# A change to a kernel

A Trainium2 kernel in raw Bass. Each change is traced through the code before it is run; then its result is given, and at the end why.

## The inputs

The reference program's inputs, by name, type and shape:

~~~text
x: float32 [1250, 512]
src: int32 [41250]
dst: int32 [41250]
L0_gnn_W1_l: float32 [512, 512]
L0_gnn_b1: float32 [512]
L0_gnn_W1_r: float32 [512, 512]
L0_gnn_W2_l: float32 [512, 512]
L0_gnn_b2: float32 [512]
L0_gnn_W2_r: float32 [512, 512]
L0_ffn_router_w1: float32 [128, 512]
L0_ffn_router_b1: float32 [128]
L0_ffn_router_w2: float32 [8, 128]
L0_ffn_router_b2: float32 [8]
L0_ffn_norm_s_w: float32 [512]
L0_ffn_norm_s_b: float32 [512]
L0_ffn_norm_t_w: float32 [512]
L0_ffn_norm_t_b: float32 [512]
L0_ffn_sp_in_w: float32 [4, 1536, 512]
L0_ffn_sp_in_b: float32 [4, 1536]
L0_ffn_sp_out_w: float32 [4, 512, 512]
L0_ffn_sp_out_b: float32 [4, 512]
L0_ffn_tq_w: float32 [4, 512, 512]
L0_ffn_tq_b: float32 [4, 512]
L0_ffn_tk_w: float32 [4, 512, 512]
L0_ffn_tk_b: float32 [4, 512]
L0_ffn_tv_w: float32 [4, 512, 512]
L0_ffn_tv_b: float32 [4, 512]
L0_ffn_tp_w: float32 [4, 512, 512]
L0_ffn_tp_b: float32 [4, 512]
L0_ffn_cross_in_w: float32 [1536, 512]
L0_ffn_cross_in_b: float32 [1536]
L0_ffn_cross_out_w: float32 [512, 512]
L0_ffn_cross_out_b: float32 [512]
L0_ffn_norm_mlp_w: float32 [512]
L0_ffn_norm_mlp_b: float32 [512]
L0_ffn_mlp_w1: float32 [2048, 512]
L0_ffn_mlp_b1: float32 [2048]
L0_ffn_mlp_w2: float32 [512, 2048]
L0_ffn_mlp_b2: float32 [512]
~~~

## The kernel

This version passes the check below. Parts that the changes do not touch are left out, as marked.

~~~python
from collections import namedtuple
from contextlib import ExitStack
import concourse.bass as bass
from concourse import mybir
F32 = mybir.dt.float32
F32R = mybir.dt.float32r
BF16 = mybir.dt.bfloat16
I32 = mybir.dt.int32
ALU = mybir.AluOpType
ACT = mybir.ActivationFunctionType
AX = mybir.AxisListType
ds = bass.ds
T, D, H, HD, NEXP = 1250, 512, 8, 64, 4
P = 125
NT = T // P
KC = D // 128
# ... lines 17 to 19 left out
EG = 4
# ... lines 21 to 24 left out
TA = T + WD
# ... lines 26 to 37 left out
UNIT = {n: 4 * i for i, n in enumerate(ORDER)}
# ... lines 39 to 48 left out
def Sems(make, prefix, names):
    names = names.split()
    return namedtuple(prefix, names)(*[make(f"{prefix}_{n}") for n in names])
class Chain:
    def __init__(self, eng, sem, base=0):
        self.eng, self.sem, self.base, self.n = eng, sem, base, 0
    def __call__(self, ins):
        self.n += 1
        ins.then_inc(self.sem, 1)
        self.eng.wait_ge(self.sem, self.base + self.n)
class Attn:
    def __init__(self, turn, causal):
        self.turn, self.causal = turn, causal
        self.S = NT // 2 if causal else NT
# ... lines 63 to 70 left out
        full, half = H * NT, H * NT // 2
# ... lines 72 to 149 left out
def gnn_ffn_program(nc, x, src, dst, weights, qkv_bias, out_bias, row_bias, ln_cols, mlp_b1,
                    router_w1, router_w2, router_b1, router_b2, out):
    with ExitStack() as ctx:
        def sb(name, shape, dt=F32):
            return ctx.enter_context(nc.sbuf_tensor(name, shape, dt))
        def sem(name):
            return ctx.enter_context(nc.semaphore(name))
        F = sb("F", [128, 22872])
        R = sb("R", [128, 22740], F32R)
        w_raw = sb("w_raw", [128, 2, 512])
        w_hi = sb("w_hi", [128, 4, 512], F32R)
        w_lo = sb("w_lo", [128, 4, 512], F32R)
        TB = sb("TB", [128, 3, 512])
        brow = sb("brow", [128, 512])
        ident = sb("ident", [128, 128])
        ones = sb("ones", [128, HD])
# ... lines 166 to 171 left out
        stats = sb("stats", [128, 2, 6])
        mv = sb("mv", [128, 2, 2])
        sd = sb("sd", [128, 2, 2])
        mr1 = sb("mr1", [128, NT, 2])
        rcnt = sb("rcnt", [128, NT, 1])
        rt = sb("rt", [128, 48])
        cntm = rt[:, 40:42]
        eps_t = sb("eps_t", [128, 1])
# ... lines 180 to 182 left out
        ps = ctx.enter_context(nc.psum_tensor("ps", [128, 8, BANK], F32))
# ... lines 184 to 189 left out
        AT = F[:, 0:NT * TA].rearrange("p (h d) -> p h d", h=NT)
        RW = rows(F[:, 12700:17820])
# ... lines 192 to 218 left out
        def zview(off, r, g, c):
            return (F[0:P, z_base + off:z_base + off + r * g * c // 2].bitcast(BF16)
# ... lines 221 to 223 left out
        sq_lo = zview(RING * EG * (WK + 128) // 2, 2, EA, 128)
        QK = F[:, 0:10000].rearrange("p (j m t) -> p j m t", j=2, m=KC)
        V = rows(F[:, 10000:15120])
        XR = cols(F[:, 10000:15000])
        PW = F[:, 15120:17872].rearrange("p (b t) -> p b t", b=2)
        PB = PW[:, :, 0:T]
# ... lines 230 to 238 stand in the diff
        comb = [TB[0:HD, b, 0:504] for b in range(2)]
        X0 = (cols(R[:, 0:5000]), cols(R[:, 5000:10000]))
        X1 = (cols(R[:, 10000:15000]), cols(R[:, 15000:20000]))
        Y = (rows(R[:, 10000:15120]), rows(R[:, 15120:20240]))
        AS = [[R[0:P, 20240 + 1250 * p + 625 * h:20240 + 1250 * p + 625 * h + 625]
               .rearrange("p (c d) -> p c d", c=5) for h in range(2)] for p in range(2)]
# ... lines 245 to 250 left out
        K_CUTS = [slice(lo, min(lo + 314, T)) for lo in range(0, T, 314)]
# ... lines 252 to 270 left out
        x1_d = nc.dram_tensor("x1_d", [NT, P, D], F32, kind="Internal").ap()
        zt_d = nc.dram_tensor("zt_d", [128, KC, T], F32, kind="Internal").ap()
        xt_d = nc.dram_tensor("xt_d", [128, KC, T], F32, kind="Internal").ap()
        qc_d = nc.dram_tensor("qc_d", [128, KC, T], F32, kind="Internal").ap()
        def passes(eng):
            widest = eng.value_load(flags[0:1, 1:2], min_val=0, max_val=T - 1)
# ... lines 277 to 283 stand in the diff
        ln1 = Sems(sem, "h", "nrm tr ev lk")
        sp = {n: Sems(sem, "cut_" + n, names) for n, names in
              dict(x="hi lo", h="hi lo", s="val hi lo", os="hi lo", t="val hi lo st0 st1", ot="hi lo", oc="hi lo",
                   m="hi lo").items()}
        pj = {n: Sems(sem, "prod_" + n, names) for n, names in
              dict(g="ps a v", qk="a", v="ps v", u="a v t", uc="ps v", m1="a v t", m2="ps a v").items()}
        A = Sems(sem, "att", "qin0 qin1 cut scores negmax exp tr hi lo pv inv ihi ilo bc bot post norm lk")
        KS_, KT_, KC_ = Attn(0, False), Attn(1, True), Attn(2, False)
        KT_.after(KS_)
        KC_.after(KT_)
        ag = [Sems(sem, f"agg{n}", "hi lo pe cnt dv") for n in range(2)]
        e = Sems(sem, "edge", "in_ lk tr mm mmd mmi base flags ev")
        key_ready, lo_sq, lo_ready, oh_used, at_zero, at_added = (
# ... lines 297 to 308 stand in the diff
            hi, lo = (v.rearrange("p i (b d) -> p i b d", b=2) for v in views)
            value = rinv.rearrange("p (b i) -> p i b", b=2)[:, i0:i1, :].unsqueeze(3).to_broadcast([P, i1 - i0, 2, HD])
            return hi, lo, value
        block = ctx.enter_context(nc.Block())
        @block.sync
        def _(eng):
            def load_units(unit, count, dram):
                for j in range(count):
                    if not isinstance(unit, int) or unit + j >= 2:
                        eng.wait_ge(w_split, 2 * (unit + j) - 2)
                    eng.dma_start(w_raw[:, j % 2, :], weights[ds(dram + j, 1), :, :].rearrange("a p c -> p (a c)")
                                  ).then_inc(w_in[j % 2], 16)
            def load_row(n, row):
# ... lines 322 to 333 stand in the diff
                        if hp:
                            eng.wait_ge(A.scores, K.super((2 * hp + b - 1) * K.S - 1))
                        for half in range(2):
                            for j, t in ((0, QSL), (1, KS)):
                                eng.dma_start(t[b][64 * half:64 * half + 64, :].bitcast(F32),
# ... lines 339 to 346 left out
            eng.dma_start(rt[:, 0:1], router_b1).then_inc(small_in, 16)
            eng.dma_start(rt[0:1, 8:16], router_b2).then_inc(small_in, 16)
            eng.wait_ge(e.mm, 2)
            eng.dma_start(mm_d.rearrange("m (q j) -> q m j", j=EJ), mm2.rearrange("q (m j) -> q m j", m=2)
                          ).then_inc(e.mmd, 16)
            eng.wait_ge(e.mmd, 16)
            for m in range(2):
                eng.dma_start(dbc[:, m, 0:EC], mm_d[m:m + 1, :].to_broadcast([P, EC])).then_inc(e.mmi, 16)
# ... lines 355 to 368 stand in the diff
            e_t = eng.value_load(idx_i[0:1, 1:2], min_val=0, max_val=NEXP - 1)
            eng.dma_start(bcol[:], qkv_bias[ds(e_s, 1), :, :].rearrange("a p c -> p (a c)")).then_inc(bcol_in[0], 16)
            eng.dma_start(ocol[:], out_bias[ds(e_s, 1), :, :].rearrange("a p c -> p (a c)")).then_inc(ocol_in[0], 16)
            load_row(2, e_s + ROWB["vs"])
            load_units(UNIT["qs"] + 2, 2, e_s * 16 + (S0 + 2))
            eng.dma_start(zt_d, ZT).then_inc(zt_st, 16)
            load_units(UNIT["ks"], 8, e_s * 16 + (S0 + 4))
            eng.wait_ge(pj["qk"].a, 8)
            eng.wait_ge(zt_st, 16)
            load_heads(KS_)
            load_units(UNIT["us"], 4, e_s * 16 + (S0 + 12))
# ... lines 380 to 382 left out
            eng.wait_ge(sp["os"].lo, KC)
            eng.wait_ge(zt_st, 16)
            eng.dma_start(ZT, zt_d).then_inc(zt_in, 16)
# ... lines 386 to 389 left out
            for k in range(KC):
                eng.wait_ge(sp["t"].val, k + 1)
                eng.dma_start(xt_d[:, k, :], PB[:, k % 2, :]).then_inc((sp["t"].st0, sp["t"].st1)[k % 2], 16)
            for m in range(4):
                eng.wait_ge(pj["qk"].a, 9 + m)
                eng.dma_start(qc_d[:, m, :], QK[:, 0, m, :]).then_inc(qc_st, 16)
# ... lines 396 to 402 left out
            eng.wait_ge(sp["t"].st0, 32)
            eng.wait_ge(sp["t"].st1, 32)
            eng.dma_start(XR, xt_d).then_inc(xr_in, 16)
            eng.dma_start(bcol[:], qkv_bias[2 * NEXP, :, :]).then_inc(bcol_in[3], 16)
            load_row(4, ROWB["vc"])
            eng.wait_ge(qc_st, 16 * 4)
            eng.dma_start(QK[:, 0, :, :], qc_d).then_inc(qc_in, 16)
            load_units(UNIT["kc"], 8, C0 + 4)
            eng.wait_ge(pj["qk"].a, 24)
            eng.wait_ge(qc_in, 16)
# ... lines 413 to 419 stand in the diff
                load_units(q * 8 + UNIT["mlp"], 4, q * 4 + M0)
                load_units(q * 8 + (UNIT["mlp"] + 4), 4, q * 4 + (M0 + 16))
            for i in range(NT):
                eng.wait_ge(fin, i + 1)
                eng.dma_start(out[i, :, :], ACC[0:P, i, :]).then_inc(out_st, 16)
            eng.wait_ge(out_st, 16 * NT)
        @block.gpsimd
        def _(eng):
            eng.memset(ident[:], 0.0).then_inc(const_ok, 1)
            eng.memset(ones[:], 1.0).then_inc(const_ok, 1)
            eng.memset(ones_r[:].bitcast(F32), 1.0).then_inc(const_ok, 1)
            eng.memset(eps_t[:], EPS).then_inc(const_ok, 1)
# ... lines 432 to 440 left out
            eng.memset(dbc[:, 0, EC:EP], float(T)).then_inc(const_ok, 1)
            eng.memset(dbc[:, 1, EC:EP], -1.0).then_inc(const_ok, 1)
            eng.memset(F[0:P, 5120:NT * TA], 0.0).then_inc(at_zero, 1)
            def hi_part(to, a):
                return eng.tensor_tensor(to, a, zero[0:to.shape[0], :].to_broadcast(list(to.shape)), ALU.add)
            def cut_unit(u, s):
# ... lines 447 to 450 left out
                else:
                    eng.wait_ge(w_in[s % 2], (u - s % 2) * 8 + 16)
                    eng.sem_inc(held, 1)
                    eng.wait_ge(w_used, u - 3)
                    eng.sem_inc(held, 1)
                hi_part(w_hi[:, s, :], w_raw[:, s % 2, :]).then_inc(w_split, 1)
                eng.wait_ge(w_split, 2 * u + 1)
                eng.tensor_tensor(w_lo[:, s, :], w_raw[:, s % 2, :], w_hi[:, s, :].bitcast(F32), ALU.subtract
                                  ).then_inc(w_split, 1)
            def cut_units(unit, end):
                for u in range(unit, end):
                    cut_unit(u, u % 4)
            def spread(K, hp):
# ... lines 464 to 467 left out
                for part in range(2):
                    hi, lo, value = inverse_part(K, part)
                    eng.tensor_tensor(hi, value, zero[0:P, :].unsqueeze(2).unsqueeze(3).to_broadcast(list(hi.shape)),
                                      ALU.add).then_inc(A.ihi, 1)
                    eng.wait_ge(A.ihi, 2 * q + part + 1)
                    eng.tensor_tensor(lo, value, hi.bitcast(F32), ALU.subtract).then_inc(A.ilo, 1)
            def unit_r():
                eng.wait_ge(x1_st, 16 * NT)
                hi_part(ident_r[:, 0:P], ident[0:P, 0:P]).then_inc(unit_ok, 1)
                eng.tensor_tensor(ident_r[:, P:P + 1], zero[0:P, :], zero[0:P, :], ALU.add).then_inc(unit_ok, 1)
                eng.wait_ge(ln2.tr, NT + 2)
                eng.memset(mask, 0.0).then_inc(mask_ok, 1)
                eng.wait_ge(mask_ok, 1)
                eng.affine_select(out=mask[:, 1:P + 1], in_=mask[:, 1:P + 1], compare_op=ALU.is_ge, fill=-1e30, base=0,
                                  pattern=[[-1, P]], channel_multiplier=1).then_inc(mask_ok, 1)
                eng.wait_ge(mask_ok, 2)
                hi_part(mask_r, mask).then_inc(mask_ok, 1)
# ... lines 485 to 491 stand in the diff
                                      ).then_inc(y_norm, 1)
                    eng.wait_ge(y_norm, i + 1)
                    eng.tensor_tensor(y, y, brow[0:P, :], ALU.add).then_inc(y_ready, 1)
                eng.wait_ge(y_ready, NT)
                eng.sem_inc(row_free, 1)
            def ahead(K):
                return 1 if K.causal else 2
            def cut_heads(K):
                for hp in range(H // 2):
                    for b in range(2):
                        n0 = K.cuts0 + 26 * hp + 13 * b
                        eng.wait_ge((A.qin0, A.qin1)[b], K.qin0 + 64 * hp + 64)
                        eng.sem_inc(held, 1)
                        hi_part(QSH[b], QSL[b].bitcast(F32)).then_inc(A.cut, 1)
                        eng.wait_ge(A.cut, n0 + 1)
                        eng.sem_inc(held, 1)
                        for part, sl in enumerate(K_CUTS):
                            keys, top_ = KS[b][64:128, sl], KT[64:128, 0:sl.stop - sl.start]
                            eng.tensor_tensor(top_, keys.bitcast(F32), zero[64:128, :].to_broadcast(list(top_.shape)),
                                              ALU.add).then_inc(A.cut, 1)
# ... lines 512 to 515 left out
                            eng.sem_inc(held, 1)
# ... lines 517 to 523 left out
                        eng.sem_inc(held, 1)
                        eng.wait_ge(pj["v"].v, NT * (K.turn + 1))
# ... lines 526 to 528 left out
                        eng.sem_inc(held, 1)
                        eng.tensor_tensor(VS[b][:, :, 64:128], vh, VS[b][:, :, 0:64].bitcast(F32), ALU.subtract
                                          ).then_inc(A.cut, 1)
                    if hp:
                        if hp == 1:
                            eng.wait_ge(w_used, UNIT[("us", "ut", "uc")[K.turn]])
                        spread(K, hp - 1)
                u = UNIT[("us", "ut", "uc")[K.turn]]
                cut_units(u, u + ahead(K))
                if K.turn == 2:
                    residual_rows()
                eng.wait_ge(A.bc, 3 * (K.pairs0 + H // 2))
            eng.wait_ge(const_ok, 12)
# ... lines 542 to 548 stand in the diff
            cut_heads(KT_)
            cut_units(UNIT["ut"] + ahead(KT_), UNIT["uc"])
            cut_heads(KC_)
            cut_units(UNIT["uc"] + ahead(KC_), UNIT["mlp"])
            for i in range(NT):
                tk = slice(P * i, P * i + P)
                eng.wait_ge(ln3.ev, i + 3)
                eng.tensor_tensor(X0[0][:, :, tk], ZT[:, :, tk], zero[:, :].unsqueeze(2).to_broadcast([128, KC, P]),
                                  ALU.add).then_inc(sp["m"].hi, 1)
            with eng.Fori(0, 2 * NQ) as q:
# ... lines 559 to 561 left out
        def _(eng):
# ... lines 563 to 566 left out
            def turn(L, b, i, source=None):
                eng.wait_ge(L.nrm, i + 1)
                eng.wait_ge(L.ev, i + 1)
                t = 2 if L is ln2 else b
                for k in range(KC):
                    a = TB[0:P, t, 128 * k:128 * k + 128] if source is None else source[:, 128 * k:128 * k + 128]
                    ins = eng.transpose(ps[:, 6 + b, P * k:P * k + P], a, ident[0:P, 0:P])
                ins.then_inc(L.tr, 1)
            def product_cols(J, unit, X, free, n0=0, k_ready=None, k0=0, last=None, rows=None):
                for m in range(4):
                    eng.wait_ge(w_split, 2 * (unit + m) + 2)
# ... lines 578 to 597 left out
            def product_part(J, i, k, unit, X, free, n0=0, ready=None, k0=0):
# ... lines 599 to 601 left out
                if i == 0:
                    eng.wait_ge(w_split, 2 * (unit + k) + 2)
# ... lines 604 to 617 left out
            def product_rows(J, unit, X, free, n0=0, ready=None, k0=0, again=False, evicted=None):
                for lo, hi in BLOCKS:
                    for k in range(KC):
                        if lo == 0:
                            eng.wait_ge(w_split, 2 * (unit + k) + 2)
# ... lines 623 to 639 left out
                eng.sem_inc(w_used, 1)
# ... lines 641 to 662 left out
            def aggregate(layer, nlo):
                L, A = (ln1, ln2)[layer], ag[layer]
                def sums(i, b):
                    eng.wait_ge(A.dv, i + 1)
                    to, cnt = ps[0:P, b, :], ps[0:P, 2 + b, 0:2]
                    def chunk_hi(h, c):
                        k = 5 * h + c
                        eng.matmul(to, AS[0][h][:, c, :], Y[0][0:P, k, :], start=(k == 0), stop=False)
                        ins = eng.matmul(to, AS[0][h][:, c, :], Y[1][0:P, k, :], start=False, stop=(k == NT - 1))
                        if layer == 0:
                            ins = eng.matmul(cnt, AS[0][h][:, c, :], ones_r[0:P, :], start=(k == 0), stop=(k == NT - 1))
                        return ins
                    for h in range(2):
                        eng.wait_ge(A.hi, 2 * i + h + 1)
                        chunk_hi(h, 0)
                        with eng.If(nlo > 0):
                            eng.wait_ge(A.lo, 2 * i + h + 1)
                            for c in range(5):
                                eng.matmul(to, AS[1][h][:, c, :], Y[0][0:P, 5 * h + c, :], start=False, stop=False)
                                if layer == 0:
                                    eng.matmul(cnt, AS[1][h][:, c, :], ones_r[0:P, :], start=False, stop=False)
# ... lines 684 to 694 stand in the diff
                    sums(2 * i2 + 1, 1)
                    finish(2 * i2, 0)
                    sums(2 * i2 + 2, 0)
                    finish(2 * i2 + 1, 1)
                sums(NT - 1, 1)
                finish(NT - 2, 0)
                finish(NT - 1, 1)
            def scores(K, n):
# ... lines 703 to 707 left out
                for i, first, blocks, _ in K.parts(n):
# ... lines 709 to 713 left out
                    while at < end:
# ... lines 715 to 725 left out
                        if diagonal:
                            d = max(at, d0)
                            col = d - d0 + 1 - odd
# ... lines 729 to 732 left out
            def turn_probs(K, n):
                eng.wait_ge(A.exp, K.super(n))
                for bank, (j0, count) in enumerate(K.spans):
# ... lines 736 to 738 left out
                    ins.then_inc(A.tr, 1)
# ... lines 740 to 768 left out
            def attend(K):
                if K.causal:
                    eng.wait_ge(unit_ok, 1)
                    eng.wait_ge(mask_ok, 3)
# ... lines 773 to 804 left out
            ins.then_inc(e.tr, 1)
            for i in range(NT):
                turn(ln0, i % 2, i, XA[0:P, i, :])
            for g in range(NG):
                group(g)
                i, k = g // KC, g % KC
                if i < NT:
                    product_part(pj["g"], i, k, UNIT["g1l"], X0, pj["g"].v, ready=sp["x"].lo)
                elif i < 2 * NT:
                    product_part(pj["g"], i - NT, k, UNIT["g1r"], X0, pj["g"].v, n0=NT)
            eng.wait_ge(e.flags, 2)
            nlo = eng.value_load(flags[0:1, 0:1], min_val=0, max_val=1)
            far_groups(passes(eng))
            aggregate(0, nlo)
            product_rows(pj["g"], UNIT["g2l"], X0, pj["g"].v, n0=2 * NT, ready=sp["h"].lo)
# ... lines 820 to 831 stand in the diff
            for k in range(KC):
                ins = eng.matmul(ps[:, 5, 8:9], w1r[:, 128 * k:128 * k + 128], rt[:, 1 + k:2 + k],
                                 start=(k == 0), stop=(k == KC - 1))
            ins.then_inc(r.h, 1)
            eng.wait_ge(r.he, 1)
            eng.matmul(ps[0:1, 5, 16:24], rt[:, 5:6], w2r, start=True, stop=True).then_inc(r.l, 1)
            product_cols(pj["qk"], UNIT["qs"], X0, pj["qk"].a, n0=0, k_ready=sp["s"].lo)
# ... lines 839 to 842 left out
            product_cols(pj["u"], UNIT["us"], X0, pj["u"].v, k_ready=sp["os"].lo)
# ... lines 844 to 856 left out
            for i in range(NT + 2):
                if i < NT:
                    product_tile(pj["uc"], i, UNIT["uc"], X1, pj["uc"].v, ready=sp["oc"].lo)
                if i >= 2:
                    j = i - 2
                    eng.wait_ge(ln3.nrm, j + 1)
                    eng.wait_ge(ln3.ev, j + 1)
# ... lines 864 to 866 left out
                    ins.then_inc(ln3.tr, 1)
            def mlp(q):
                u = 8 * q + UNIT["mlp"]
                if isinstance(q, int):
                    eng.wait_ge(sp["m"].lo, NT)
# ... lines 872 to 879 left out
        def _(eng):
            eng.wait_ge(const_ok, 5)
            def deviation(L, b, n):
                eng.wait_ge(L.var, n + 1)
                eng.activation(sd[0:P, b, 0:1], mv[0:P, b, 1:2], ACT.Sqrt, bias=eps_t[0:P, :]).then_inc(L.std, 1)
            def cols_out(L, b, i, func=ACT.Copy):
                eng.wait_ge(L.tr, i + 3)
                eng.activation(ZT[:, :, ds(i * P, P)],
                               ps[:, 6 + b, 0:KC * P].rearrange("p (k t) -> p k t", k=KC), func).then_inc(L.ev, 1)
            def cut_hi(S, get, X, affine):
                for k in range(KC):
                    if affine:
                        eng.wait_ge(S.val, k + 1)
                    eng.activation(X[0][:, k, :], get(k), ACT.Copy).then_inc(S.hi, 1)
            def bias_cols(J, unit, dst_, bias, scale, n0=0):
                for m in range(4):
                    eng.wait_ge(w_used, unit + m + 1)
                    eng.activation(dst_[:, m, :], flat(m % 2)[:, 0:T], ACT.Identity, bias=bias[:, m:m + 1],
                                   scale=scale).then_inc(J.a, 1)
            def attend(K):
                def exponentials(n):
                    eng.wait_ge(A.negmax, K.super(n))
                    if n >= 2:
                        eng.wait_ge(A.tr, K.bank(n - 2, 2))
                    h = n // K.S
                    for part, (i, at, blocks, first) in enumerate(K.parts(n)):
                        u = NT * (h % 2) + i
                        ins = eng.activation(PW[0:P, n % 2, P * first:P * first + P * blocks],
                                             flat(n % 2)[0:P, at:at + P * blocks], ACT.Exp,
                                             bias=ngm[0:P, 2 * (n % 2) + part:2 * (n % 2) + part + 1],
                                             accum_out=rsum[:, h // 2 % 2, u:u + 1])
                    ins.then_inc(A.exp, 1)
                def probs_hi(n):
# ... lines 913 to 915 left out
                    for bank, part, lo, hi in K.runs[n % K.S]:
                        j0 = K.spans[bank][0]
                        eng.wait_ge(A.tr, K.bank(n, bank))
                        eng.activation(probs_run(K, n, 0, part, lo, hi),
                                       ps[0:P, 3 * (n % 2) + bank, P * (lo - j0):P * (hi - j0)]
                                       .rearrange("p (c t) -> p c t", c=hi - lo), ACT.Copy).then_inc(A.hi, 1)
                def bottom(m):
# ... lines 923 to 926 left out
                    eng.activation(comb[m % 2][:, 0:w], ps[64:128, pair_bank(m), 0:w], ACT.Copy).then_inc(A.bot, 1)
                exponentials(0)
                for n in range(K.N + 2):
# ... lines 930 to 935 left out
                    if n == K.ends:
# ... lines 937 to 939 left out
                        for part in range(2):
                            hi, _, value = inverse_part(K, part)
                            eng.activation(hi, value, ACT.Copy).then_inc(A.ihi, 1)
            eng.wait_ge(e.tr, 1)
            for bank, t in ((4, loT), (5, keyT)):
                eng.activation(t[:, 0:EC].rearrange("p (q j) -> p j q", j=EJ),
                               ps[0:P, bank, 0:EC].rearrange("p (j q) -> p j q", j=EJ), ACT.Copy).then_inc(e.ev, 1)
# ... lines 947 to 951 left out
            eng.wait_ge(ln0.ev, NT + 2)
            cut_hi(sp["x"], lambda k: ZT[:, k, :], X0, False)
            def rows_hi(J, n0, first_i=0, end_i=NT, at=bank_of):
                for i in range(first_i, end_i):
                    eng.wait_ge(J.ps, n0 + i + 1)
                    eng.activation(Y[0][0:P, i, :], ps[0:P, at(i), :], ACT.Copy).then_inc(J.a, 1)
            def aggregate(layer):
                A, L = ag[layer], (ln1, ln2)[layer]
                def stage(i):
                    for h in range(2):
                        eng.wait_ge(A.pe, 2 * i + h + 1)
# ... lines 963 to 984 stand in the diff
                    eng.wait_ge(lo_ready, g - 1)
                for c in range(EA):
                    ins = eng.activation(sq_lo[:, g % 2, c, :], iota_b[:, 0:128], ACT.Square,
                                         bias=loT[:, EG * g + c:EG * g + c + 1])
                ins.then_inc(lo_sq, 1)
            def one_hots(g):
# ... lines 991 to 993 left out
                eng.activation(oh_lo[:, g % RING, 0:EA, :].rearrange("p g c -> p (g c)"),
                               sq_lo[:, g % 2, :, :].rearrange("p g c -> p (g c)"), ACT.Relu,
                               bias=ones[0:P, 0:1], scale=-1.0).then_inc(lo_ready, 1)
            eng.wait_ge(const_ok, 12)
            eng.wait_ge(sp["x"].lo, KC)
# ... lines 999 to 1006 left out
            eng.wait_ge(at_added, NG)
            eng.wait_ge(at_done, 1)
            aggregate(0)
            eng.wait_ge(ln1.ev, NT + 2)
            cut_hi(sp["h"], lambda k: ZT[:, k, :], X0, False)
# ... lines 1012 to 1021 stand in the diff
            cut_hi(sp["s"], lambda k: PB[:, k % 2, :], X0, True)
            eng.wait_ge(biasq, 1)
            bias_cols(pj["qk"], UNIT["qs"], QK[:, 0], bcol_q, SCALE)
            bias_cols(pj["qk"], UNIT["ks"], QK[:, 1], bcol[:, 4:8], 1.0)
            attend(KS_)
# ... lines 1027 to 1029 left out
            def out_hi(J, n0, X=X0):
                for m in range(4):
                    eng.wait_ge(J.v, n0 + m + 1)
                    eng.activation(X[0][:, m, :], PB[:, m % 2, :], ACT.Copy).then_inc(J.a, 1)
# ... lines 1034 to 1036 left out
            eng.wait_ge(biasq, 2)
            bias_cols(pj["qk"], UNIT["qc"], QK[:, 0], bcol_q, SCALE)
            eng.wait_ge(biasq, 3)
            eng.wait_ge(qc_st, 16 * 4)
# ... lines 1041 to 1049 left out
            for i in range(NT + 2):
                if i < NT:
                    eng.wait_ge(ln3.var, i + 1)
                    eng.activation(sd[0:P, i % 2, 0:1], mv[0:P, i % 2, 1:2], ACT.Sqrt, bias=eps_t[0:P, :]
                                   ).then_inc(ln3.std, 1)
                if i >= 2:
                    j = i - 2
                    eng.wait_ge(ln3.tr, j + 3)
# ... lines 1058 to 1060 left out
                    ins.then_inc(ln3.ev, 1)
            def mlp(q):
                for m in range(4):
                    eng.wait_ge(w_used, 8 * q + (UNIT["mlp"] + m + 1))
                    if not isinstance(q, int) or 4 * q + m >= 2:
                        eng.wait_ge(pj["m1"].t, 4 * q + m - 1)
                    b1 = b1col[:, m:m + 1] if isinstance(q, int) else b1col[:, ds(4 * q + m, 1)]
                    eng.activation(PB[:, m % 2, :], flat(m % 2)[:, 0:T], ACT.Gelu, bias=b1).then_inc(pj["m1"].a, 1)
# ... lines 1069 to 1072 left out
        def _(eng):
            for s, n in ((ln0.tr, 2), (ln0.ev, 2), (ln1.tr, 2), (ln1.ev, 2), (ln2.tr, 2), (ln2.ev, 2), (ln3.tr, 2),
                         (ln3.ev, 2), (ag[0].pe, 2), (ag[0].dv, 2), (ag[1].pe, 2), (ag[1].dv, 2)):
                eng.sem_inc(s, n)
            link = Chain(eng, e.lk)
            eng.wait_ge(e.in_, 32)
            eng.tensor_copy(s_f, s_i).then_inc(e.lk, 1)
            eng.tensor_copy(d_f, d_i).then_inc(e.lk, 1)
            link.n = 2
            eng.wait_ge(e.lk, 2)
# ... lines 1083 to 1091 left out
            def stat(L, b, source, c):
                eng.sem_inc(held, 1)
                c(eng.bn_stats(stats[0:P, b, :], source))
                eng.sem_inc(held, 1)
                eng.bn_aggr(mv[0:P, b, :], stats[0:P, b, :]).then_inc(L.var, 1)
            c = Chain(eng, ln0.lk)
            for i in range(NT + 1):
# ... lines 1099 to 1103 left out
                if i:
# ... lines 1105 to 1107 left out
                    eng.tensor_scalar(XA[0:P, i - 1, :], XA[0:P, i - 1, :], mv[0:P, b, 0:1], sd[0:P, b, 1:2],
                                      ALU.subtract, ALU.mult).then_inc(ln0.nrm, 1)
            eng.wait_ge(const_ok, 12)
            eng.wait_ge(e.mmi, 32)
            eng.wait_ge(e.ev, 2)
# ... lines 1113 to 1119 left out
            for u in range(2):
                eng.tensor_scalar(lo_b[:, :, :, u], lo4[:, :, EA:EG], -1.0, None, ALU.mult).then_inc(e.base, 1)
                eng.tensor_scalar(key_b[:, :, :, u], key4, 1.0, None, ALU.mult).then_inc(e.base, 1)
            eng.tensor_scalar(first_d, lowest[0:1, :], 1.0, None, ALU.mult).then_inc(e.base, 1)
# ... lines 1124 to 1127 left out
            eng.tensor_scalar(flags[:, 0:1], top[:, 0:1], 1.0, None, ALU.mult).then_inc(e.flags, 1)
            eng.tensor_scalar(flags[:, 1:2], top[:, 1:2], 1.0, None, ALU.mult).then_inc(e.flags, 1)
            def cut_lo(S, get, X):
                for k in range(KC):
                    eng.wait_ge(S.hi, k + 1)
                    eng.tensor_tensor(X[1][:, k, :], get(k), X[0][:, k, :].bitcast(F32), ALU.subtract).then_inc(S.lo, 1)
            def cut_affine(S, w, b, X, stored=False):
                for k in range(KC):
# ... lines 1136 to 1139 left out
                    eng.tensor_scalar(PB[:, k % 2, :], ZT[:, k, :], lncol[:, w, k:k + 1], lncol[:, b, k:k + 1],
                                      ALU.mult, ALU.add).then_inc(S.val, 1)
# ... lines 1142 to 1148 left out
            eng.wait_ge(ln0.ev, NT + 2)
# ... lines 1150 to 1155 left out
            def row_bias(J, dst_, n0, i, at=bank_of):
                eng.wait_ge(J.ps, n0 + i + 1)
                eng.tensor_tensor(dst_[0:P, i, :], ps[0:P, at(i), :], brow[0:P, :], ALU.add).then_inc(J.v, 1)
            def rows_bias(J, dst_, n0, row):
                eng.wait_ge(row_in, 16 * row)
# ... lines 1161 to 1163 left out
                eng.sem_inc(row_free, 1)
            def aggregate(layer, nlo):
                A, L = ag[layer], (ln1, ln2)[layer]
                def stage_lo(i):
                    with eng.If(nlo > 0):
                        for h in range(2):
                            eng.wait_ge(A.hi, 2 * i + h + 1)
# ... lines 1171 to 1209 stand in the diff
                        stage_lo(2 * i2 + b + 1)
                        finish(2 * i2 + b, b)
                stage_lo(NT - 1)
                finish(NT - 2, 0)
                finish(NT - 1, 1)
            def one_hots(g):
# ... lines 1216 to 1234 left out
            def far_groups(extra):
# ... lines 1236 to 1238 left out
                with eng.If(extra > 0):
                    with eng.Fori(0, extra):
                        n = eng.snap(links)
                        eng.tensor_scalar(keyT, keyT, float(WK), None, ALU.subtract).then_inc(far.lk, 1)
                        eng.wait_ge(far.lk, n + 1)
                        eng.tensor_scalar(lowest, lowest, float(WD), float(T), ALU.add, ALU.min).then_inc(far.lk, 1)
                        eng.wait_ge(far.lk, n + 2)
                        eng.tensor_scalar(first_d, lowest[0:1, :], 1.0, None, ALU.mult).then_inc(far.lk, 1)
                        eng.wait_ge(far.lk, n + 3)
# ... lines 1248 to 1263 left out
                eng.sem_inc(at_done, 1)
            eng.wait_ge(e.base, 5)
            eng.wait_ge(sp["x"].lo, KC)
# ... lines 1267 to 1304 left out
            def attend(K):
# ... lines 1306 to 1312 left out
                def probs_lo(n):
                    for bank, part, lo, hi in K.runs[n % K.S]:
                        j0 = K.spans[bank][0]
                        eng.wait_ge(A.hi, K.run(n, bank))
                        eng.tensor_tensor(probs_run(K, n, 1, part, lo, hi),
                                          ps[0:P, 3 * (n % 2) + bank, P * (lo - j0):P * (hi - j0)]
                                          .rearrange("p (c t) -> p c t", c=hi - lo),
                                          probs_run(K, n, 0, part, lo, hi).bitcast(F32), ALU.subtract).then_inc(A.lo, 1)
# ... lines 1321 to 1334 left out
                def inverses(pair):
# ... lines 1336 to 1339 left out
                    eng.reciprocal(rinv, rsum[:, pair % 2, :]).then_inc(A.inv, 1)
                def inverses_lo(pair):
                    for part in range(2):
                        eng.wait_ge(A.ihi, 2 * (K.pairs0 + pair) + part + 1)
                        hi, lo, value = inverse_part(K, part)
                        eng.tensor_tensor(lo, value, hi.bitcast(F32), ALU.subtract).then_inc(A.ilo, 1)
                def normalise(pair, j, bank):
# ... lines 1347 to 1352 left out
                    eng.tensor_tensor(o, by, o, ALU.mult).then_inc(A.norm, 1)
# ... lines 1354 to 1370 left out
            def out_val(J, unit, n0, residual=False, X=X0):
                for m in range(4):
                    eng.wait_ge(w_used, unit + m + 1)
                    if residual:
                        ins = eng.scalar_tensor_tensor(out=PB[:, m % 2, :], in0=flat(m % 2)[:, 0:T],
                                                       scalar=ocol[:, m:m + 1], in1=XR[:, m, :], op0=ALU.add, op1=ALU.add)
                    else:
                        ins = eng.tensor_scalar(PB[:, m % 2, :], flat(m % 2)[:, 0:T], ocol[:, m:m + 1], None, ALU.add)
                    ins.then_inc(J.v, 1)
                    eng.wait_ge(J.a, n0 + m + 1)
                    eng.tensor_tensor(X[1][:, m, :], PB[:, m % 2, :], X[0][:, m, :].bitcast(F32), ALU.subtract
                                      ).then_inc(J.t, 1)
            eng.wait_ge(small_in, 64)
            eng.wait_ge(r.h, 1)
            cut_affine(sp["s"], 0, 1, X0)
            scaled_bias(1, bcol_in[0])
            rows_bias(pj["v"], V, 0 * NT, 3)
            link = Chain(eng, A.lk)
            attend(KS_)
            cut_lo(sp["os"], lambda k: ZT[:, k, :], X0)
            eng.wait_ge(ocol_in[0], 16)
            out_val(pj["u"], UNIT["us"], 0, X=X1)
            scaled_bias(2, bcol_in[1])
            eng.wait_ge(zt_in, 16)
            eng.wait_ge(pj["u"].t, 4)
            cut_affine(sp["t"], 2, 3, X0, stored=True)
# ... lines 1397 to 1401 left out
            eng.wait_ge(xr_in, 16)
# ... lines 1403 to 1406 left out
            J = pj["uc"]
            c = Chain(eng, ln3.lk)
            def attended(i):
# ... lines 1410 to 1412 left out
                eng.tensor_tensor(y, ps[0:P, 6 + i % 2, :], y, ALU.add).then_inc(J.v, 1)
                eng.wait_ge(J.v, i + 1)
                stat(ln3, i % 2, y, c)
            def normed(i):
                b = i % 2
                eng.wait_ge(ln3.std, i + 1)
                c(eng.reciprocal(sd[0:P, b, 1:2], sd[0:P, b, 0:1]))
                eng.wait_ge(ln3.tr, i + 1)
                eng.tensor_scalar(TB[0:P, b, :], YL[0:P, i, :], mv[0:P, b, 0:1], sd[0:P, b, 1:2],
                                  ALU.subtract, ALU.mult).then_inc(ln3.nrm, 1)
            def lo_tile(i):
                tk = slice(P * i, P * i + P)
                eng.wait_ge(sp["m"].hi, i + 1)
                eng.tensor_tensor(X0[1][:, :, tk], ZT[:, :, tk], X0[0][:, :, tk].bitcast(F32), ALU.subtract
                                  ).then_inc(sp["m"].lo, 1)
# ... lines 1428 to 1434 left out
            for i in range(NT):
                if i == NT - 1:
                    eng.wait_ge(acc_ok, 1)
                eng.tensor_tensor(ACC[0:P, i, :], YL[0:P, i, :], XL[0:P, i, :], ALU.add).then_inc(acc_ok, 1)
            eng.wait_ge(acc_ok, NT)
            eng.wait_ge(row_in, 16 * 7)
            for i in range(NT):
                eng.tensor_tensor(ACC[0:P, i, :], ACC[0:P, i, :], brow[0:P, :], ALU.add).then_inc(pj["m2"].a, 1)
# ... lines 1443 to 1528 left out
~~~

## The check

Each version is built for the chip and then run in the instruction-level simulator with its race detector on. The run must end, and the outputs must be finite and agree with the reference within bounds. A version can fail by a data race, a semaphore race, a deadlock, NaN or inf, wrong values, a read of memory that it has not written, or a refusal by the build. The simulator fills memory that was never written with NaN and refuses most reads of bytes that still belong to an earlier tile.

## Change 1, to the kernel above

~~~diff
--- before.py
+++ after.py
@@ -230,9 +230,10 @@
         ACC = rows(F[:, 0:5120])
         XL = rows(F[:, 4880:10000])
         YL = V
-        w1r = F[:, 15120:15632]
-        w2r = F[:, 15632:15640]
-        prow = F[0:1, 15700:16212]
+        w1r = w_raw[:, 0, :]
+        w2r = F[:, 17820:17828]
+        y_sum = brow[0:P, :]
+        x_again = [F[0:P, 17872 + 512 * i:18384 + 512 * i] for i in range(NT - 1)] + [TB[0:P, 0, :]]
         rsum = TB[0:P, 2, 0:4 * NT].rearrange("p (a n) -> p a n", a=2)
         rinv = TB[0:P, 2, 4 * NT:6 * NT]
         ngm = TB[0:P, 2, 64:68]
@@ -277,7 +278,7 @@
             return eng.snap((widest * 205) >> 12)
         const_ok, small_in, w_split, w_used = (sem(n) for n in ("const_ok", "small_in", "w_split", "w_used"))
         w_in = [sem("w_in0"), sem("w_in1")]
-        ln_names = "src0 src1 var std nrm tr ev lk"
+        ln_names = "var std nrm tr ev lk"
         ln0, ln2, ln3 = (Sems(sem, n, ln_names) for n in ("lnx", "lnz", "lnm"))
         y_norm, y_ready = sem("y_norm"), sem("y_ready")
         x_in = [sem(f"x_in{i}") for i in range(3)]
@@ -297,12 +298,12 @@
             sem(n) for n in ("key_ready", "lo_sq", "lo_ready", "oh_used", "at_zero", "at_added"))
         far = Sems(sem, "far", "lk ready used added")
         at_done = sem("at_done")
-        r = Sems(sem, "router", "in_ sums row tr col h he l i lk")
+        r = Sems(sem, "router", "in_ sums tr col h he l i lk")
         bcol_in = [sem(f"bcol_in{i}") for i in range(4)]
         ocol_in = [sem(f"ocol_in{i}") for i in range(2)]
-        row_in, row_free, xr_in, qc_st, qc_in, zt_in, x1_st, fin, out_st, biasq, mask_ok, ysum, zt_st, held = (
+        row_in, row_free, xr_in, qc_st, qc_in, zt_in, x1_st, fin, out_st, biasq, mask_ok, ysum, xa_in, x_sum, xl_in, zt_st, held = (
             sem(n) for n in ("row_in", "row_free", "xr_in", "qc_st", "qc_in", "zt_in", "x1_st", "fin", "out_st",
-                             "biasq", "mask_ok", "ysum", "zt_st", "held"))
+                             "biasq", "mask_ok", "ysum", "xa_in", "x_sum", "xl_in", "zt_st", "held"))
         unit_ok, acc_ok = sem("unit_ok"), sem("acc_ok")
         def inverse_part(K, part):
             i0, i1, views = spread_views(K)[part]
@@ -322,12 +323,6 @@
                 if n:
                     eng.wait_ge(row_free, n)
                 eng.dma_start(brow[0:P, :], row_bias[ds(row, 1), :].to_broadcast([P, D])).then_inc(row_in, 16)
-            def load_tiles(L, source):
-                with eng.Fori(0, NT // 2) as i2:
-                    for b in range(2):
-                        eng.wait_ge(L.tr, 2 * i2 + b + 1)
-                        eng.dma_start(TB[0:P, b, :], source[ds(2 * i2 + b, 1), :, :].rearrange("a p f -> p (a f)")
-                                      ).then_inc((L.src0, L.src1)[b], 16)
             def load_heads(K):
                 for hp in range(H // 2):
                     for b in range(2):
@@ -355,14 +350,18 @@
             load_row(0, ROWB["g1"])
             load_units(0, 16, G0)
             load_row(1, ROWB["g2"])
-            load_tiles(ln2, x)
+            eng.wait_ge(sp["h"].lo, KC)
+            eng.wait_ge(ln1.tr, NT + 2)
+            for i in range(NT):
+                eng.dma_start(x_again[i], x[i, :, :]).then_inc(xa_in, 16)
+            eng.wait_ge(w_split, 30)
+            eng.dma_start(w1r, router_w1).then_inc(r.in_, 16)
+            eng.dma_start(w2r, router_w2).then_inc(r.in_, 16)
             with eng.Fori(0, NT) as i:
                 eng.wait_ge(ysum, i + 1)
                 eng.dma_start(x1_d[ds(i, 1), :, :].rearrange("a p f -> p (a f)"),
                               RW[0:P, ds(i, 1), :].rearrange("p a f -> p (a f)")).then_inc(x1_st, 16)
             eng.wait_ge(x1_st, 16 * NT)
-            eng.dma_start(w1r, router_w1).then_inc(r.in_, 16)
-            eng.dma_start(w2r, router_w2).then_inc(r.in_, 16)
             eng.wait_ge(r.i, 2)
             e_s = eng.value_load(idx_i[0:1, 0:1], min_val=0, max_val=NEXP - 1)
             load_units(UNIT["qs"], 2, e_s * 16 + S0)
@@ -413,7 +412,7 @@
             load_heads(KC_)
             load_row(5, ROWB["uc"])
             eng.wait_ge(A.cut, 39 * H)
-            eng.dma_start(XL[0:P], x1_d.rearrange("i p f -> p i f")).then_inc(ln3.src0, 16)
+            eng.dma_start(XL[0:P], x1_d.rearrange("i p f -> p i f")).then_inc(xl_in, 16)
             load_units(UNIT["uc"], 4, C0 + 12)
             load_row(6, ROWB["m2"])
             with eng.Fori(0, NQ) as q:
@@ -485,7 +484,7 @@
             def residual_rows():
                 eng.wait_ge(A.cut, 39 * H)
                 eng.wait_ge(row_in, 16 * 6)
-                eng.wait_ge(ln3.src0, 16)
+                eng.wait_ge(xl_in, 16)
                 for i in range(NT):
                     y = YL[0:P, i, :]
                     eng.tensor_scalar(y, XL[0:P, i, :], mr1[0:P, i, 0:1], mr1[0:P, i, 1:2], ALU.subtract, ALU.mult
@@ -542,7 +541,14 @@
             cut_units(0, 4)
             eng.wait_ge(ln0.tr, NT + 2)
             eng.memset(F[0:P, 0:5120], 0.0).then_inc(at_zero, 1)
-            cut_units(4, UNIT["us"])
+            cut_units(4, UNIT["qs"])
+            eng.wait_ge(xa_in, 16 * NT)
+            for i in range(NT):
+                eng.wait_ge(pj["g"].v, 3 * NT + i + 1)
+                eng.sem_inc(held, 1)
+                rw = RW[0:P, i, :]
+                eng.tensor_tensor(rw, rw, x_again[i], ALU.add).then_inc(x_sum, 1)
+            cut_units(UNIT["qs"], UNIT["us"])
             unit_r()
             cut_heads(KS_)
             cut_units(UNIT["us"] + ahead(KS_), UNIT["ut"])
@@ -684,11 +690,14 @@
                         for c in range(1, 5):
                             ins = chunk_hi(h, c)
                         ins.then_inc(A.pe, 1)
+                if layer:
+                    for i in range(NT + 2):
+                        if i < NT:
+                            sums(i, i % 2)
+                        if i >= 2:
+                            turn(L, i % 2, i - 2)
+                    return
                 def finish(i, b):
-                    if layer == 1:
-                        eng.wait_ge(ysum, i + 1)
-                        eng.matmul(ps[0:1, 4, :], ones[0:P, 0:1], TB[0:P, b, :], start=False, stop=False
-                                   ).then_inc(r.sums, 1)
                     turn(L, b, i)
                 sums(0, 0)
                 with eng.Fori(0, NT // 2 - 1) as i2:
@@ -820,12 +829,10 @@
             product_rows(pj["g"], UNIT["g2r"], X0, pj["g"].v, n0=3 * NT, again=True)
             eng.wait_ge(pj["g"].v, 4 * NT)
             eng.wait_ge(e.ev, 2)
-            eng.matmul(ps[0:1, 4, :], ident[0:1, 1:2], brow[0:1, :], start=True, stop=False)
             aggregate(1, nlo)
-            eng.matmul(ps[0:1, 4, :], ident[0:1, 1:2], brow[0:1, :], start=False, stop=True).then_inc(r.tr, 1)
-            eng.wait_ge(r.row, 1)
+            eng.wait_ge(r.sums, NT - 1)
             for k in range(KC):
-                ins = eng.matmul(ps[:, 5, k:k + 1], prow[:, 128 * k:128 * k + 128], ones[0:1, 0:1], start=True, stop=True)
+                ins = eng.matmul(ps[:, 5, k:k + 1], y_sum[:, 128 * k:128 * k + 128], ones[0:P, 0:1], start=True, stop=True)
             ins.then_inc(r.tr, 1)
             eng.wait_ge(r.in_, 32)
             eng.wait_ge(r.col, 1)
@@ -963,22 +970,35 @@
                         eng.activation(AS[0][h], AT[0:P, 5 * h:5 * h + 5, ds(i * P, P)], ACT.Copy).then_inc(A.hi, 1)
                 def finish(i, b):
                     cols_out(L, b, i, ACT.Copy if layer else ACT.Relu)
-                def deviations(i, b):
-                    if layer:
-                        deviation(L, b, 2 * i)
-                        deviation(L, b, 2 * i + 1)
+                def half(i, h):
+                    if i < NT:
+                        eng.wait_ge(A.pe, 2 * i + h + 1)
+                        eng.activation(AS[0][h], AT[0:P, 5 * h:5 * h + 5, P * i:P * i + P], ACT.Copy).then_inc(A.hi, 1)
+                if layer:
+                    for n in range(3):
+                        half(n // 2, n % 2)
+                    for i in range(NT + 2):
+                        half(i + 1, 1)
+                        if i < NT:
+                            eng.wait_ge(L.var, 2 * i + 1)
+                            eng.activation(sd[0:P, i % 2, 0:1], mr1[0:P, i, 1:2], ACT.Sqrt, bias=eps_t[0:P, :]
+                                           ).then_inc(L.std, 1)
+                        if i >= 2:
+                            finish(i - 2, i % 2)
+                        half(i + 2, 0)
+                        if i < NT:
+                            eng.wait_ge(L.var, 2 * i + 2)
+                            eng.activation(sd[0:P, i % 2, 1:2], mv[0:P, i % 2, 1:2], ACT.Sqrt, bias=eps_t[0:P, :]
+                                           ).then_inc(L.std, 1)
+                    return
                 stage(0)
                 stage(1)
-                deviations(0, 0)
                 with eng.Fori(0, NT // 2 - 1) as i2:
                     stage(2 * i2 + 2)
                     finish(2 * i2, 0)
-                    deviations(2 * i2 + 1, 1)
                     stage(2 * i2 + 3)
                     finish(2 * i2 + 1, 1)
-                    deviations(2 * i2 + 2, 0)
                 finish(NT - 2, 0)
-                deviations(NT - 1, 1)
                 finish(NT - 1, 1)
             def squares(g):
                 if g >= 2:
@@ -1012,10 +1032,7 @@
             rows_hi(pj["g"], 2 * NT)
             aggregate(1)
             eng.wait_ge(r.tr, 1)
-            eng.wait_ge(x1_st, 16 * NT)
-            eng.activation(prow, ps[0:1, 4, :], ACT.Copy, scale=1.0 / T).then_inc(r.row, 1)
-            eng.wait_ge(r.tr, 2)
-            eng.activation(rt[:, 1:5], ps[:, 5, 0:4], ACT.Copy).then_inc(r.col, 1)
+            eng.activation(rt[:, 1:5], ps[:, 5, 0:4], ACT.Copy, scale=1.0 / T).then_inc(r.col, 1)
             eng.wait_ge(small_in, 64)
             eng.wait_ge(r.h, 1)
             eng.activation(rt[:, 5:6], ps[:, 5, 8:9], ACT.Gelu, bias=rt[:, 0:1]).then_inc(r.he, 1)
@@ -1171,39 +1188,60 @@
                             eng.tensor_tensor(AS[1][h], AT[0:P, 5 * h:5 * h + 5, ds(i * P, P)], AS[0][h].bitcast(F32),
                                               ALU.subtract).then_inc(A.lo, 1)
                 def finish(i, b):
-                    c = Chain(eng, L.lk, (8 if layer else 2) * i)
+                    c = Chain(eng, L.lk, 2 * i)
                     rc = rcnt[0:P, ds(i, 1), :].rearrange("p a c -> p (a c)")
                     rw = RW[0:P, ds(i, 1), :].rearrange("p a f -> p (a f)")
                     eng.wait_ge(A.pe, 2 * i + 4)
-                    if layer == 0:
-                        c(eng.tensor_scalar(cntm[0:P, b:b + 1], ps[0:P, 2 + b, 0:1], 1.0, None, ALU.max))
-                        c(eng.reciprocal(rc, cntm[0:P, b:b + 1]))
-                        eng.wait_ge(L.tr, i + 1)
-                        eng.scalar_tensor_tensor(out=TB[0:P, b, :], in0=ps[0:P, b, :], scalar=rc, in1=rw,
-                                                 op0=ALU.mult, op1=ALU.add).then_inc(L.nrm, 1)
-                        eng.wait_ge(L.nrm, i + 1)
-                        eng.sem_inc(A.dv, 1)
-                        return
-                    c(eng.scalar_tensor_tensor(out=rw, in0=ps[0:P, b, :], scalar=rc, in1=rw, op0=ALU.mult, op1=ALU.add))
+                    c(eng.tensor_scalar(cntm[0:P, b:b + 1], ps[0:P, 2 + b, 0:1], 1.0, None, ALU.max))
+                    c(eng.reciprocal(rc, cntm[0:P, b:b + 1]))
+                    eng.wait_ge(L.tr, i + 1)
+                    eng.scalar_tensor_tensor(out=TB[0:P, b, :], in0=ps[0:P, b, :], scalar=rc, in1=rw,
+                                             op0=ALU.mult, op1=ALU.add).then_inc(L.nrm, 1)
+                    eng.wait_ge(L.nrm, i + 1)
                     eng.sem_inc(A.dv, 1)
-                    eng.wait_ge((L.src0, L.src1)[b], (i - b) * 8 + 16)
-                    c(eng.tensor_tensor(rw, rw, TB[0:P, b, :], ALU.add))
-                    stat(L, b, rw, c)
+                def residual(i):
+                    b, rw = i % 2, RW[0:P, i, :]
+                    eng.wait_ge(A.pe, 2 * i + 4)
+                    eng.wait_ge(x_sum, i + 1)
+                    eng.scalar_tensor_tensor(out=rw, in0=ps[0:P, b, :], scalar=rcnt[0:P, i, :], in1=rw,
+                                             op0=ALU.mult, op1=ALU.add).then_inc(A.dv, 1)
+                    eng.wait_ge(A.dv, i + 3)
+                    c(eng.bn_stats(stats[0:P, b, :], rw))
+                    eng.bn_aggr(mr1[0:P, i, :], stats[0:P, b, :]).then_inc(L.var, 1)
+                def first_norm(i):
+                    b, rw, y = i % 2, RW[0:P, i, :], TB[0:P, i % 2, :]
                     eng.wait_ge(L.std, 2 * i + 1)
-                    c(eng.reciprocal(sd[0:P, b, 1:2], sd[0:P, b, 0:1]))
-                    m1 = mr1[0:P, ds(i, 1), :].rearrange("p a c -> p (a c)")
-                    eng.tensor_copy(m1[:, 0:1], mv[0:P, b, 0:1]).then_inc(L.lk, 1)
-                    eng.tensor_copy(m1[:, 1:2], sd[0:P, b, 1:2]).then_inc(L.lk, 1)
-                    eng.tensor_scalar(TB[0:P, b, :], rw, mv[0:P, b, 0:1], sd[0:P, b, 1:2],
-                                      ALU.subtract, ALU.mult).then_inc(ysum, 1)
-                    c.n += 2
+                    if i == 0:
+                        eng.wait_ge(x_sum, NT)
+                    c(eng.reciprocal(mr1[0:P, i, 1:2], sd[0:P, b, 0:1]))
+                    eng.tensor_scalar(y, rw, mr1[0:P, i, 0:1], mr1[0:P, i, 1:2], ALU.subtract, ALU.mult).then_inc(ysum, 1)
                     eng.wait_ge(ysum, i + 1)
-                    stat(L, b, TB[0:P, b, :], c)
+                    c(eng.bn_stats(stats[0:P, b, :], y))
+                    eng.bn_aggr(mv[0:P, b, :], stats[0:P, b, :]).then_inc(L.var, 1)
+                    if i:
+                        if i >= 2:
+                            eng.wait_ge(r.sums, i - 1)
+                        eng.tensor_tensor(y_sum, TB[0:P, 0, :] if i == 1 else y_sum, y, ALU.add).then_inc(r.sums, 1)
+                def second_norm(i):
+                    b = i % 2
                     eng.wait_ge(L.std, 2 * i + 2)
-                    c(eng.reciprocal(sd[0:P, b, 1:2], sd[0:P, b, 0:1]))
+                    c(eng.reciprocal(mv[0:P, b, 1:2], sd[0:P, b, 1:2]))
                     eng.wait_ge(L.tr, i + 2)
-                    eng.tensor_scalar(TB[0:P, 2, :], TB[0:P, b, :], mv[0:P, b, 0:1], sd[0:P, b, 1:2],
+                    eng.tensor_scalar(TB[0:P, 2, :], TB[0:P, b, :], mv[0:P, b, 0:1], mv[0:P, b, 1:2],
                                       ALU.subtract, ALU.mult).then_inc(L.nrm, 1)
+                if layer:
+                    c = Chain(eng, L.lk)
+                    stage_lo(0)
+                    for i in range(NT + 1):
+                        if i + 1 < NT:
+                            stage_lo(i + 1)
+                        if i < NT:
+                            residual(i)
+                        if i:
+                            second_norm(i - 1)
+                        if i < NT:
+                            first_norm(i)
+                    return
                 stage_lo(0)
                 with eng.Fori(0, NT // 2 - 1) as i2:
                     for b in range(2):
~~~

### Trace

1. Inventory, in diff order.
 - Views: `w1r` becomes `w_raw[:, 0, :]`, `w2r` becomes `F[:, 17820:17828]`, `prow` goes, `y_sum` is `brow`, and `x_again` takes F 17872 to 22480 plus `TB[0:P, 0, :]`.
 - Semaphores: `src0`, `src1` and `r.row` go; `xa_in`, `x_sum` and `xl_in` come.
 - Sync: `load_tiles` goes, ten x loads come, and the router weight loads move ahead of the `x1_d` stores.
 - The XL load and `residual_rows` use `xl_in`.
 - GpSimd: `cut_units` is split at `UNIT["qs"]`, with `RW += x_again` between.
 - TensorE: layer 1 is unrolled, the bank 4 sums go, and bank 5 gets `y_sum` times ones.
 - ScalarE: `half` and the deviations are interleaved; the `prow` copy goes together with its `x1_st` wait.
 - VectorE: `residual`, `first_norm` and `second_norm` replace the layer 1 `finish`.

2. x loads. The last slice ends at 17872 + 512*9 = 22480, inside 22872. `sp["h"].lo` at 4 means both cuts have read their source. `ln1.tr` at NT+2 means every layer 0 transpose out of TB has finished. Ten DMAs share `xa_in`, but the only wait is for 160, the full total. The Trainium skill's DMA page says only the full increment means that the data landed. The definition of `ZT` is left out. If it covers 17872:22872, its next writer is `cols_out` for `ln2`, which needs `second_norm(0)`. That follows `first_norm(0)`, which waits for `x_sum` NT. Tile 9 in TB slot 0 is covered by the same wait. Closed.

3. Does w1r collide with a weight unit? With 4 units per name and 16 loaded, `qs` is unit 16. Slot 0's last user below 16 is unit 14, whose two parts bring `w_split` to 30, and sync waits for 30. Unit 16 is loaded after `r.i` at 2, which comes from the router's logits, after the `w1r` matmuls. The load counts on `r.in_`, so `w_in` keeps its values. `w2r` lies just past RW's end at 17820 and below `x_again`. Closed for the printed users.

4. RW sum on GpSimd. It waits for `pj["g"].v` at 3*NT+i+1, so the g2r bias row i is written. Both inputs are SBUF fp32 from partition 0, which GpSimd may read. `residual(i)` waits for `x_sum` at i+1. Could the queue block? Units up to 15 are cut before the `xa_in` wait, so g2r can finish, and from GpSimd sync needs only `w_split` 30. No cycle.

5. Semaphore counts in the layer 1 pipeline.
 - `ag[1].dv` starts at 2 and `residual(i)` takes it to i+3, the value waited for. `sums(i)` needs i+1, hence `residual(i-2)`, the previous reader of that bank.
 - `half(i,h)` needs `pe` 2i+h+1. With the initial 2, that means `sums(i-1)` has finished half h.
 - `r.sums` gets one increment for each i from 1 to 9, and TensorE waits for NT-1 = 9.

6. Deadlock, with `nlo > 0`.
 - First trip: ScalarE does halves (0,0), (0,1), (1,0), (1,1). VectorE does `stage_lo(0)`, `stage_lo(1)`, `residual(0)`, `first_norm(0)`. The deviation for `std` 1 follows half (1,1), which needs `pe` 4, hence `sums(0)`, which is available.
 - Middle, i=5: `stage_lo(6)` needs half (6,1), which needs `pe` 14 from `sums(5)`. That needs `dv` 6 from `residual(3)`, already done. `second_norm(4)` needs `tr` 6, hence `turn(3)`, which follows `sums(5)` and `second_norm(3)`. ScalarE's `finish(3)` needs the same `tr` 6.
 - Last: `half` skips i>=10, `turn(8)` and `turn(9)` run at PE trips 10 and 11, and ScalarE finishes 8 and 9. No cycle.

7. Small buffers. `mr1[i,1]` is variance, read by ScalarE before `std` 2i+1, then overwritten by the reciprocal. `sd[b,0]` and `sd[b,1]` are separate cells, and each rewrite waits for a later `var`. `mv[b]` is rewritten by `first_norm(i+2)` after `second_norm(i+1)` waited for `tr` i+3, which implies `nrm` i+1. `stats[b]` is reused only after an `std` that follows its `bn_aggr`. TB slot 0 is read by the y_sum add at i=1 and rewritten at i=2. Between them VectorE waits for completions of later instructions of its own FIFO queue, such as `dv` 5. The `y_sum` read after write is waited through `r.sums`. Closed.

8. `y_sum` over `brow`: the last g2 bias row is complete when `x_sum` reaches NT. The next `brow` load follows `r.i`, after TensorE read `y_sum`. Summing over 125 partitions with ones and scaling by 1/T on the copy gives the former mean. `r.tr` is now incremented once and waited for at 1. Values agree.

9. Waits removed together with `prow`. Formerly ScalarE ran `eng.wait_ge(x1_st, 16 * NT)` before writing `prow`, and `r.row` carried that order to TensorE. Sync also issued the router weight loads only after the same wait, so `r.in_` at 32 implied it too. Either path made `r.h` imply that every store of RW to `x1_d` had landed. Who relied on that? VectorE runs `eng.wait_ge(small_in, 64)`, `eng.wait_ge(r.h, 1)`, then `cut_affine(sp["s"], 0, 1, X0)`, which writes `PB[:, k % 2, :]`.

10. Addresses. PB slot 0 is F 15120 to 16370. Slot 1 begins at 15120 + 1376 = 16496 and ends at 17746. RW row i is 12700 + 512*i, so row 9 is 17308 to 17820 and row 7 is 16284 to 16796. PB thus overwrites parts of rows 4 to 9, all sources of `x1_d` stores.

11. Does another order survive? The store of row 9 is issued after `ysum` 10. The new route to `r.h` is `r.sums` 9, the bank 5 matmuls, `r.tr`, `r.col`, and `r.in_` 32 from loads issued before the stores. The DMA page of the Trainium skill says completion is not FIFO per issuing engine, and those loads precede the stores anyway. `r.l` and `r.i` also lack `x1_st`. GpSimd's `unit_r` waits for `x1_st`, but its `unit_ok` and `mask_ok` are waited for by TensorE only in attention, later. Sync's own `x1_st` wait leads to the bias loads, and `scaled_bias` takes `bcol_in[0]` after the PB writes. No printed wait restores the order. Four lines inside `cut_affine` and the VectorE stretch around the router are left out.

12. Weighing. The pipeline, the x slices and the weight slot hold. The fault found is the VectorE write of PB against DMA reads of RW still in flight. It is formerly ordered by the removed ScalarE wait and by the position of the router loads, and now by nothing printed. Timing might often let the stores finish first, yet nothing orders them, which a race detector reports. The forecast is a data race on F between the `x1_d` stores and `cut_affine`, unless an unprinted VectorE wait covers it.

Verdict before the run: it fails with a data race (chance of passing: 36 in 100).

### Result

The version failed with a data race.

~~~text
RaceCondition: Single-core race (core 0)
WRITE(F) without proper synchronization with prior op READ(F) that updates x1_st to 80, but this WRITE only waited on x1_st >= 0. The prior op is SDMA packets on HWDGE queue of SP (qSPDynamicHW) engines 0,1,2,3,4 (#46 on engine 0).
Prior Instruction I-134 :  SP DMACopy out=[dt.float32@x1_d_set:R[SP_tmp_124][[512, 125], [1, 512]], R64[SP_bcreg1_lo:SP_bcreg1_hi]] in=[dt.float32@F_set:R[SP_tmp_132][[22872, 125], [1, 512]], R64[SP_bcreg1_lo:SP_bcreg1_hi]] queue=qSPDynamicHW mode=Copy oob_is_err=True cce_op=AluOpType.bypass single_packet=False ant_dge_precooked=True  update:S[x1_st]+=16
Current Instruction I-19502 : DVE TensorScalarPtr wait:S[router_h]>=1 out=[dt.float32@F_set+15120:[[22872, 128], [1, 1250]]] in=[dt.float32@F_set+17872:[[22872, 128], [1, 1250]], dt.float32@lncol_set:[[24, 128], [1, 1]], dt.float32@lncol_set+4:[[24, 128], [1, 1]]] op0=AluOpType.mult reverse0=False op1=AluOpType.add reverse1=False apply_transpose=False is_tensor_scalar_addr=False is_scalar_tensor_tensor=False is_tensor_tensor_scan=False negate_second_output=False  update:S[cut_s_val]++1
~~~

## Trying a fix

Steps 9 to 11 found this fault. I-134 is the `x1_d` store: `x1_st` 80 is its fifth, row 4 of `RW`, F 14748 to 15260. I-19502 is `cut_affine` writing 15120 to 16370 after only `router_h`. VectorE needs its own `x1_st` wait, which also covers its later V writes.

~~~diff
--- before.py
+++ after.py
@@ -1421,4 +1421,5 @@
             eng.wait_ge(small_in, 64)
             eng.wait_ge(r.h, 1)
+            eng.wait_ge(x1_st, 16 * NT)
             cut_affine(sp["s"], 0, 1, X0)
             scaled_bias(1, bcol_in[0])
~~~

The wait for 160 counts all ten stores in full, so every DMA read of RW precedes the PB writes and the later V writes, and engines that wait for VectorE inherit the order. It cannot block: the stores need only `ysum`, completed earlier on VectorE, and `w_split` 30 from GpSimd, which needs nothing later. No count or space changes. The remaining risk is a second fault in left-out lines after this point. Chance of passing: 86 in 100.

The patched version passed the check.

The run confirms that this one wait closes the reported race and that no second fault shows; the patched version was not run on a chip. It cures the fault, giving up only overlap of the PB writes, and of VectorE's work after them, with unfinished stores. Two "only"s are too narrow: `eng.wait_ge(small_in, 64)` also precedes I-19502, and before the stores sync also waits for `sp["h"].lo` and `ln1.tr`, both from earlier work.

## Why change 1 failed

The deciding rule comes from the Trainium skill's DMA page: only the full increment shows that a DMA is done, so the ten stores need 160. Before the change, `r.h` implied that total twice, through ScalarE's wait ahead of `prow` and through router loads issued after sync's wait. A chip is exposed too: the DMA and VectorE are unsynchronised, and a late read would put PB values into `x1_d`, which is later loaded into XL. How often it would happen is not run.

The trace in hindsight. The cause was reached before the run. Step 9 decided it by listing the waits lost with `prow`, step 10 gave the overlap, and step 11 found no other path; all three hold. Step 2 guessed that `ZT` might start at 17872, and the message shows that the read of I-19502 starts there. Step 11 left open the unprinted lines of `cut_affine` and the VectorE router stretch; the result shows that they hold no covering `x1_st` wait. The pass of the patched version agrees with the closures in steps 2 to 8 as far as the simulator goes; on a chip they are not run.

To carry over. When a change deletes a staging copy or moves loads ahead of stores, list what each removed or bypassed wait implied, and check every later overwrite of the stores' source buffer for a remaining path to their full completion count.
